# A change to a kernel

A Trainium2 kernel in raw Bass. Each change is traced through the code before it is run; then its result is given, and at the end why.

## The inputs

From the reference program:

~~~python
kernel_name = 'mk_recurrent_d1_jaxref_r4_9cc255'
~~~

The reference program's inputs, by name, type and shape:

~~~text
L0_attn_u: float32 [8, 1024, 256]
L0_attn_D: float32 [256]
L0_attn_Lambda_re: float32 [64]
L0_attn_Lambda_im: float32 [64]
L0_attn_log_dt: float32 [256]
L0_attn_W_re: float32 [256, 64]
L0_attn_W_im: float32 [256, 64]
L0_ffn_w_gate: float32 [704, 256]
L0_ffn_w_up: float32 [704, 256]
L0_ffn_w_down: float32 [256, 704]
~~~

## The kernel

This version passes the check below. Parts that the changes do not touch are left out, as marked.

~~~python
from contextlib import ExitStack
import numpy as np
import concourse.bass as bass
from concourse import mybir
F32 = mybir.dt.float32
F16 = mybir.dt.float16
BF16 = mybir.dt.bfloat16
U32 = mybir.dt.uint32
ALU = mybir.AluOpType
ACT = mybir.ActivationFunctionType
AX_X = mybir.AxisListType.X
RMAX = bass.bass_isa.ReduceOp.max
P = 128
SEQS, LSEQ, H = 8, 1024, 256
NT = SEQS * LSEQ // P
NP = NT // 2
BPS = LSEQ // P
TAPS = 128
NS = 64
I = 704
BLK = 16
NB = I // BLK
XB = H // BLK
KT = H // P
RT = (I + P - 1) // P
NC11 = 2 * I // P
G8 = 8
EPS = 1e-5
TINY = 1e-12
SHRINK = 1.0 + 2.0 ** -22
XS = 2.0 ** 11
CS = 2.0 ** 8
MAGIC = 1.5 * 2.0 ** 23
SQ = 0.15625 * 2.0 ** 22
C0 = 1.375 * 2.0 ** 22
EXPONENT = 0x7F800000
class Steps:
    def __init__(self, eng, sem):
        self.eng, self.sem, self.n = eng, sem, 0
    def mark(self, ins):
        ins.then_inc(self.sem, 1)
        self.n = self.n + 1
        return ins
    def settle(self, upto=None):
        self.eng.wait_ge(self.sem, self.n if upto is None else upto)
def after(eng, sem, value):
    if not isinstance(value, int) or value > 0:
        eng.wait_ge(sem, value)
def build(nc, u, u_rev, D, Lre, Lim, logdt, Wre, Wim, wg, wu, wd, out):
    kpad = nc.dram_tensor("kpad", (H, 2, 3 * P), F16)
    u_t = u.rearrange("s l h -> (s l) h").rearrange("(t p) h -> p t h", p=P)
    urev = u_rev.rearrange("t p h -> p t h")
    out_t = out.rearrange("s l h -> (s l) h").rearrange("(t p) h -> p t h", p=P)
    with ExitStack() as ctx:
        ctx.enter_context(nc.allow_non_contiguous_dma(reason="a small load of D"))
        def sb(name, shape, dt):
            return ctx.enter_context(nc.sbuf_tensor(name, shape, dt))
        def sem(name):
            return ctx.enter_context(nc.semaphore(name))
        xh = sb("xh", [P, H, 2, NT], F16)
        gbuf = sb("gbuf", [P, NT, H], F32)
        wgu = sb("wgu", [P, 2, KT, 2 * I], F16)
        wdh = sb("wdh", [P, NC11, H], F16)
        wdl = sb("wdl", [P, RT, H], F16)
        id16 = sb("id16", [P, P], F16)
# ... lines 66 to 71 left out
        def carve(words):
            used[0] += words
            assert used[0] <= 14336
            return work[:, used[0] - words:used[0]]
        hbuf = [carve(2 * I) for _ in range(2)]
        rbuf = carve(I)
        hilo = [carve(2 * I).bitcast(F16).rearrange("p (t c) -> p t c", t=2) for _ in range(2)]
        sg = carve(I)
        hT = [carve(I).bitcast(F16).rearrange("p (c t) -> p c t", c=NC11) for _ in range(2)]
        tpl_words = [carve(4 * 2 * P) for _ in range(2)]
        tpl = [words.bitcast(F16).rearrange("p (r c) -> p r c", c=2 * P) for words in tpl_words]
        LOOP_ONLY = used[0]
# ... lines 84 to 92 left out
        d_bf, r_f16 = rbuf.bitcast(BF16), rbuf.bitcast(F16)
        xd_bf, xr_f16 = xr.bitcast(BF16), xr.bitcast(F16)
        su = [0]
        def small(words):
            su[0] += words
            assert su[0] <= 800
            return sm[:, su[0] - words:su[0]]
        HB, XH = slice(0, 2 * NB), slice(2 * NB, 2 * NB + 2 * XB)
        bm, s_, rs, fl = (small(2 * NB + 2 * XB) for _ in range(4))
        shi, slo = small(NB + XB).bitcast(BF16), small(NB + XB).bitcast(F16)
        mt, p2, ti = small(2), small(2), small(2)
        gsc = [small(2) for _ in range(2)]
        rs_c, nm_c = small(NT), small(NT)
        fin = [carved.rearrange("p (t h) -> p t h", t=4) for carved in (tpl_words[0], tpl_words[1], xin_words, xhl_words)]
        ps = ctx.enter_context(nc.psum_tensor("ps", [P, 4096], F32))
        p_gu = ps[:, 0:2 * I]
        p_hT = ps[:, 1536:1536 + I].bitcast(F16).rearrange("p (c t) -> p c t", c=NC11)
        p_dn = ps[:, 2560:3072].rearrange("p (t h) -> p t h", t=2)
        p_cv = ps[:, 3072:3584].rearrange("p (c t) -> p c t", c=G8)
        p_xT = ps[:, 3584:4096].bitcast(F16).rearrange("p (t c k) -> p t c k", t=2, c=4)
        yv = xh[:, :, :, :].rearrange("p h a t -> p (h a t)").bitcast(F32).rearrange(
            "p (g t c) -> p g t c", g=H // G8, c=G8)
        s_small = sem("s_small")
        s_wn = sem("s_wn")
        s_d = sem("s_d")
        s_w = sem("s_w")
        s_xa = [sem(f"s_xa{i}") for i in range(4)]
        s_const = sem("s_const")
        dve_n = sem("dve_n")
        act_n = sem("act_n")
# ... lines 123 to 189 left out
        hl_v = sem("hl_v")
        hT_p = sem("hT_p")
        hT_a = sem("hT_a")
        dn_p = sem("dn_p")
        g_a = sem("g_a")
# ... lines 195 to 197 left out
        f_l = sem("f_l")
        f_out = [sem(f"f_out{i}") for i in range(4)]
        RW = RT * H
        WW = 2 * RW + 2 * I
        scr = [0]
        def scratch(words):
            scr[0] += words
            assert scr[0] <= LOOP_ONLY - 2 * H
            return work[:, scr[0] - words:scr[0]]
# ... lines 207 to 240 left out
        W_MATS = ((0, nbk), (nbk, 2 * nbk), (2 * nbk, WW // BLK))
# ... lines 242 to 249 left out
        def scaled(m):
            a, b = W_MATS[m]
            return wbk[:, a:b], wbm[:, a:b].rearrange("p (b o) -> p b o", o=1).to_broadcast([P, b - a, BLK])
        C_GATE, C_FLOOR, C_DOWN, C_CONV, C_ROUND = range(5)
# ... lines 254 to 264 left out
        NF = NT // 4
        S_CONV, S_OUT = NP // 4, NP // 4 * 3
        PEEL = 4
        FIRST = (NP - 2 - S_OUT) * 2 + 2
        @block.sync
        def _(sp):
            def load_x(p, par):
                after(sp, x_n, p - 1)
                sp.dma_start(xin[par], u_t[:, bass.ds(p * 2, 2), :]).then_inc(x_in[par], 16)
            sp.dma_start(dt, bass.AP(logdt.tensor, logdt.offset, [[0, P], [1, H]])).then_inc(s_small, 16)
            for m, w in enumerate((Lre, Lim)):
                dst = (lre, lim)[m]
                for half in range(2):
                    sp.dma_start(dst[64 * half:64 * half + 64, :], w.rearrange("(n o) -> n o", o=1)).then_inc(s_small, 16)
            for m, w in enumerate((Wre, Wim)):
                for half in range(2):
# ... lines 281 to 284 left out
            for m, w in enumerate((wg, wu)):
                base = wraw[:, m * RW:(m + 1) * RW].rearrange("p (t k) -> p t k", k=H)
                sp.dma_start(base[:, 0:RT - 1, :], w[0:(RT - 1) * P, :].rearrange("(t p) k -> p t k", p=P)).then_inc(s_w, 16)
                sp.dma_start(base[0:I - (RT - 1) * P, RT - 1, :], w[(RT - 1) * P:I, :]).then_inc(s_w, 16)
            sp.dma_start(wraw[:, 2 * RW:].rearrange("p (t i) -> p t i", t=2),
                         wd.rearrange("(t p) i -> p t i", p=P)).then_inc(s_w, 16)
            for i in range(4):
                sp.dma_start(gbuf[:, 16 * i:16 * i + 16, :], urev[:, 16 * i:16 * i + 16, :]).then_inc(s_xa[i], 16)
            for p in range(2):
                load_x(p, p)
            load_x(2, 0)
            sp.wait_ge(k_zero, 1)
            for lo in (0, 2 * P - 1):
                w = P - 1 if lo == 0 else P
                sp.dma_start(kpad.ap()[:, :, lo:lo + w].rearrange("(p a) b i -> p (a b) i", p=P),
                             zero.bitcast(F16).rearrange("p (r i) -> p r i", i=P)[:, :, 0:w]).then_inc(k_pad, 16)
            def store_filter():
                sp.wait_ge(k_split, 2)
                for part, src in enumerate((kh, kl)):
                    for a in range(8):
                        sp.dma_start(
                            bass.AP(kpad, part * 3 * P + P - 1 + 16 * a, [[6 * P, 16], [16 * 6 * P, 16], [1, 16]]),
                            src[a::8, :].rearrange("p (g b) -> p g b", b=16)).then_inc(k_dram, 16)
            def load_t(n, par):
                after(sp, cv_h, n - 1)
                sp.dma_start(tpl[par], bass.AP(kpad, n * (4 * 6 * P), [[1, P], [3 * P, 8], [1, 2 * P]])
                             ).then_inc(t_in[par], 16)
            def final_in(n, par):
                sp.dma_start(fin[par], u_t[:, bass.ds(n * 4, 4), :]).then_inc(f_in[par], 16)
            def final_out(n, par):
                sp.wait_ge(f_m, n + 1)
                sp.dma_start(out_t[:, bass.ds(n * 4, 4), :], fin[par]).then_inc(f_out[par], 16)
            def finals(n):
                for par in range(2):
                    final_out(n + par, par)
                for par in range(2):
                    sp.wait_ge(f_out[par], n * 8 + 16)
                    final_in(n + 2 + par, par)
            for it in range(PEEL):
# ... lines 324 to 346 left out
            for n in range(2):
                final_in(n, n)
            for it in range(S_OUT, NP - 1):
                if it + 3 < NP:
                    load_x(it + 3, (it + 3) % 2)
                n = 2 * (it - S_OUT)
                if it < NP - 2:
                    finals(n)
                else:
                    sp.wait_ge(x_n, NP)
                    final_in(FIRST, 2)
                    sp.wait_ge(x_tp, NP)
                    final_in(FIRST + 1, 3)
                    for par in range(2):
                        final_out(n + par, par)
            for par in range(2):
                sp.wait_ge(f_l, par + 1)
                sp.dma_start(out_t[:, 4 * (FIRST + par):4 * (FIRST + par + 1), :], fin[2 + par]).then_inc(f_out[2 + par], 16)
            for par in range(2):
                sp.wait_ge(f_out[par], 16 * (FIRST // 2))
                sp.wait_ge(f_out[2 + par], 16)
        @block.gpsimd
        def _(pool):
            own = Steps(pool, pool_n)
            nc.gpsimd.memset(dk, 0.0).then_inc(s_const, 1)
            for t in (id16[:], id32):
                own.mark(nc.gpsimd.memset(t, 0.0))
                own.settle()
                own.mark(nc.gpsimd.affine_select(out=t, in_=t, compare_op=ALU.not_equal, fill=1.0, base=0,
                                                 pattern=[[-1, P]], channel_multiplier=1))
            own.mark(nc.gpsimd.memset(flip, 0.0))
            own.settle()
            own.mark(nc.gpsimd.affine_select(out=flip, in_=flip, compare_op=ALU.not_equal, fill=1.0, base=1 - P,
# ... lines 380 to 389 left out
            pool.wait_ge(k_zero, 1)
            def h_inverse(p, par):
                pool.wait_ge(rs_ok, p + 4)
                hb = hbuf[par][:, I:2 * I].rearrange("p (j b) -> p j b", j=BLK)
                nc.gpsimd.tensor_tensor(hb, hb, rs[:, NB:2 * NB].rearrange("p (o b) -> p o b", o=1).to_broadcast([P, BLK, NB]),
                                        ALU.mult).then_inc(v_p, 1)
            def x_inverse(p):
                pool.wait_ge(rs_ok, p + 1)
                v = xn.rearrange("p (t j b) -> p t j b", t=2, j=BLK)
                sc = rs[:, XH].rearrange("p (t o b) -> p t o b", t=2, o=1).to_broadcast([P, 2, BLK, XB])
                nc.gpsimd.tensor_tensor(v, v, sc, ALU.mult).then_inc(x_v, 1)
            def x_round(p):
                pool.wait_ge(x_e, p - 1)
                nc.gpsimd.tensor_tensor(xn, xe, xn, ALU.subtract).then_inc(x_ra, 1)
                pool.wait_ge(x_ra, p - 1)
                nc.gpsimd.tensor_tensor(xr_f16, xe, xn, ALU.subtract).then_inc(x_r, 1)
            def x_parts(p, par):
                pool.wait_ge(x_r, p + 1)
                pool.wait_ge(lo_ok, p + 1)
                after(pool, x_tp, p - 1)
                r = xr_f16.rearrange("p (t j b) -> p t j b", t=2, j=BLK)
                for part, sc in enumerate((shi, slo)):
                    o = xhl[par][:, :, part * H:(part + 1) * H].rearrange("p t (j b) -> p t j b", j=BLK)
                    nc.gpsimd.tensor_tensor(
                        o, r, sc[:, XH].rearrange("p (t o b) -> p t o b", t=2, o=1).to_broadcast([P, 2, BLK, XB]),
                        ALU.mult).then_inc(x_hl, 1)
            def a_low(g):
                pool.wait_ge(a_hi, g + 1)
                nc.gpsimd.tensor_tensor(xh[:, :, 1, bass.ds(g * 4, 4)].rearrange("p h t -> p t h"),
                                        gbuf[:, bass.ds(g * 4, 4), :],
                                        xh[:, :, 0, bass.ds(g * 4, 4)].rearrange("p h t -> p t h"), ALU.subtract
                                        ).then_inc(a_lo, 1)
            def final(n, par):
                pool.wait_ge(g_a, n * 4 + 4)
                g4 = gbuf[:, bass.ds(n * 4, 4), :]
                gc = g4.rearrange("p t (g c) -> p t g c", c=G8)
                nc.gpsimd.tensor_tensor(gc, gc, yv[:, :, bass.ds(n * 4, 4), :].rearrange("p g t c -> p t g c"),
                                        ALU.mult).then_inc(f_p, 1)
                pool.wait_ge(f_p, n + 1)
                pool.wait_ge(f_in[par], (n - par) * 8 + 16)
                nc.gpsimd.tensor_tensor(fin[par], fin[par], g4, ALU.add).then_inc(f_m, 1)
            def step(it, par, x, ch, a2=False, out=False):
                if ch and not out:
                    h_inverse(it - 1, 1 - par)
                if x:
                    x_inverse(it + 2)
                if out:
                    final(2 * (it - S_OUT), 0)
                if a2:
                    x_round(it + 2)
                if x:
                    x_parts(it + 2, par)
                if a2:
                    a_low(it * 2)
                if out:
                    final(2 * (it - S_OUT) + 1, 1)
# ... lines 446 to 461 left out
            pool.wait_ge(k_af, 1)
            nc.gpsimd.memset(sd_lo[:, :, I:RT * P], 0.0).then_inc(w_pad, 1)
            pool.wait_ge(w_sc, 1)
            pool.wait_ge(w_rp, 2)
            q, sc = scaled(2)
            nc.gpsimd.tensor_tensor(q, q, sc, ALU.mult).then_inc(w_d, 1)
            x_inverse(0)
            x_parts(0, 0)
            x_inverse(1)
            x_parts(1, 1)
            for it in range(PEEL):
                step(it, it % 2, True, it >= 1, a2=True)
                if it == 0:
                    pool.wait_ge(k_max, 1)
                    nc.gpsimd.partition_all_reduce(mxo[:, 3:4], mxi[:, 3:4], P, RMAX).then_inc(k_all, 1)
            with pool.Fori(0, (S_CONV - PEEL) // 2) as q:
                for par in range(2):
                    step(q * 2 + (PEEL + par), par, True, True, a2=True)
            with pool.Fori(0, (S_OUT - S_CONV) // 2) as q:
                for par in range(2):
                    step(q * 2 + (S_CONV + par), par, True, True)
            pool.wait_ge(cv_e, H // G8)
            for it in range(S_OUT, NP + 1):
                step(it, it % 2, it < NP - 2, it >= NP - 1, out=it < NP - 1)
        @block.scalar
        def _(act):
            def a_scale(g):
                for t in range(4):
                    tile = gbuf[:, bass.ds(g * 4 + t, 1), :].rearrange("p o h -> p (o h)")
                    ins = nc.scalar.activation(tile, tile, ACT.Identity, scale=rs_c[:, bass.ds(g * 4 + t, 1)],
                                               bias=nm_c[:, bass.ds(g * 4 + t, 1)])
                ins.then_inc(a_xs, 1)
            def a_high(g, count):
                act.wait_ge(a_xs, count)
                nc.scalar.activation(xh[:, :, 0, bass.ds(g * 4, 4)].rearrange("p h t -> p t h"),
                                     gbuf[:, bass.ds(g * 4, 4), :], ACT.Copy).then_inc(a_hi, 1)
            def x_norm(p, par):
                act.wait_ge(x_in[par], (p - par) * 8 + 16)
                after(act, x_r, p)
                for t in range(2):
                    ins = nc.scalar.activation(
                        xn[:, t * H:(t + 1) * H].rearrange("p (j b) -> p b j", j=BLK),
                        xin[par][:, t, :].rearrange("p (b j) -> p b j", j=BLK), ACT.Identity,
                        scale=rstd[:, bass.ds(p * 2 + t, 1)], bias=nmr[:, bass.ds(p * 2 + t, 1)])
                ins.then_inc(x_n, 1)
            def x_square(p, plus=False):
                act.wait_ge(x_v, p + 1)
                after(act, x_hl, p * 2)
                nc.scalar.activation(xd_bf, xn, ACT.Square, scale=float(SQ ** 0.5)).then_inc(x_sq, 1)
                if plus:
                    act.wait_ge(x_sq, p + 1)
                    nc.scalar.activation(xe, xd_bf, ACT.Identity, bias=con[:, C_ROUND:C_ROUND + 1]).then_inc(x_e, 1)
            def x_copy(p, par):
                act.wait_ge(x_tp, p + 1)
                after(act, gu_p, p * 2 - 2)
                nc.scalar.copy(xT[par], p_xT).then_inc(x_tc, 1)
            def h_copy(n, par):
                act.wait_ge(hT_p, n + 1)
                after(act, dn_p, n - 1)
                nc.scalar.copy(hT[par], p_hT).then_inc(hT_a, 1)
            def silu_gate(m):
                act.wait_ge(gu_p, m + 1)
                after(act, h_v, m)
                nc.scalar.activation(sg, p_gu[:, 0:I], ACT.Silu, scale=con[:, C_GATE:C_GATE + 1]).then_inc(sg_a, 1)
            def silu_out(n, t, par):
                act.wait_ge(dn_p, n + 1)
                nc.scalar.activation(gbuf[:, bass.ds(n, 1), :].rearrange("p o h -> p (o h)"), p_dn[:, t, :], ACT.Silu,
                                     scale=gsc[par][:, t:t + 1]).then_inc(g_a, 1)
            def square(p, par):
                after(act, hl_v, p)
                for t, done in enumerate((v_v, v_p)):
                    act.wait_ge(done, p + 1)
                    nc.scalar.activation(d_bf[:, t * I:t * I + I], hbuf[par][:, t * I:t * I + I], ACT.Square,
                                         scale=float(SQ ** 0.5)).then_inc(sq_a, 1)
            def y_copy(c8):
                act.wait_ge(cv_h, c8 * 2 + 2)
                nc.scalar.activation(yv[:, bass.ds(c8, 1), :, :].rearrange("p o t c -> p (o t) c"),
                                     p_cv.rearrange("p c t -> p t c"), ACT.Copy,
                                     scale=con[:, C_CONV:C_CONV + 1]).then_inc(cv_e, 1)
            def step(it, par, xs, xt, gu, ch, td, a2=False, cv=False):
                if td:
                    h_copy(it * 2 - 4, 0)
                if a2:
                    a_scale(it * 2)
                if gu:
                    silu_gate(it * 2)
                if ch:
                    square(it - 1, 1 - par)
                if td:
                    if a2:
                        act.wait_ge(a_lo, it - 1)
                        act.wait_ge(a_lv, it - 1)
                    silu_out(it * 2 - 4, 0, par)
                if xs > 0:
                    x_square(it + 2, a2)
                if a2:
                    a_high(it * 2, it + (NT // 8 + 1))
                    a_high(it * 2 + 1, it + (NT // 8 + 1))
                if cv:
                    y_copy(it * 2 - 2 * S_CONV)
                if td:
                    h_copy(it * 2 - 3, 1)
                if gu:
                    silu_gate(it * 2 + 1)
                if xt:
                    x_copy(it + 1, 1 - par)
                if xs > 1:
                    x_norm(it + 3, 1 - par)
                if td:
                    silu_out(it * 2 - 3, 1, par)
                if cv:
                    y_copy(it * 2 - 2 * S_CONV + 1)
            act.wait_ge(s_small, 16 * 5)
            nc.scalar.activation(dt, dt, ACT.Exp).then_inc(k_exp, 1)
            nc.scalar.activation(lre, lre, ACT.Exp).then_inc(k_exp, 1)
# ... lines 577 to 603 left out
            for m in range(2):
                act.wait_ge(w_g, m + 1)
                nc.scalar.copy(gu_hi[m], gu_src[m]).then_inc(w_h, 1)
            act.wait_ge(w_d, 1)
            for k in range(2):
                nc.scalar.copy(dn_hi[k], dn_src).then_inc(w_h, 1)
            def weights_out(n0, n1):
                for n in range(n0, n1, 2):
                    act.wait_ge(w_tr, n + 1)
                    src, dst = w_out[n]
                    nc.scalar.copy(dst, src).then_inc(w_ca, 1)
            act.wait_ge(k_pad, 32)
            x_norm(1, 1)
# ... lines 617 to 630 left out
            act.wait_ge(con_ok, 1)
            with act.Fori(0, (S_OUT - S_CONV) // 2) as q:
                for par in range(2):
                    step(q * 2 + (S_CONV + par), par, 2, True, True, True, True, cv=True)
            with act.Fori(0, (NP - 4 - S_OUT) // 2) as q:
                for par in range(2):
                    step(q * 2 + (S_OUT + par), par, 2, True, True, True, True)
            step(NP - 4, 0, 2, True, True, True, True)
            step(NP - 3, 1, 1, True, True, True, True)
            step(NP - 2, 0, 0, True, True, True, True)
            step(NP - 1, 1, 0, False, True, True, True)
            step(NP, 0, 0, False, False, True, True)
            step(NP + 1, 1, 0, False, False, False, True)
        @block.vector
        def _(dve):
            own = Steps(dve, dve_n)
            V = nc.vector
            def a_low(g):
                dve.wait_ge(a_hi, g + 1)
                V.tensor_tensor(xh[:, :, 1, bass.ds(g * 4, 4)].rearrange("p h t -> p t h"),
                                gbuf[:, bass.ds(g * 4, 4), :],
                                xh[:, :, 0, bass.ds(g * 4, 4)].rearrange("p h t -> p t h"), ALU.subtract
                                ).then_inc(a_lv, 1)
            def scales(p, par, x, ch):
                cols = slice(0 if ch else 2 * NB, 2 * NB + 2 * XB if x else 2 * NB)
                if x:
                    dve.wait_ge(x_n, p + 4)
                    own.mark(V.tensor_reduce(bm[:, XH].rearrange("p (t b) -> p t b", t=2),
                                             xn.rearrange("p (t j b) -> p t b j", t=2, j=BLK),
                                             AX_X, ALU.max, apply_absolute_value=True))
                if ch:
                    dve.wait_ge(h_v, p * 2 + 2)
                    own.mark(V.tensor_reduce(bm[:, HB].rearrange("p (t b) -> p t b", t=2),
                                             hbuf[par].rearrange("p (t j b) -> p t b j", t=2, j=BLK),
                                             AX_X, ALU.max, apply_absolute_value=True))
                after(dve, x_hl, p * 2 + 6 if x else 2 * NP)
                own.settle()
                own.mark(V.scalar_tensor_tensor(rs[:, cols], bm[:, cols], SHRINK / 6.0, fl[:, cols], ALU.mult, ALU.max))
                rs_done = own.n
                own.mark(V.scalar_tensor_tensor(s_[:, cols], bm[:, cols], 1.0 / 6.0, fl[:, cols], ALU.mult, ALU.max))
                own.settle(rs_done)
                V.reciprocal(rs[:, cols], rs[:, cols]).then_inc(rs_ok, 1)
                return cols
            def h_inverse(p, par, both):
                own.settle()
                own.mark(V.tensor_reduce(mt, s_[:, HB].rearrange("p (t b) -> p t b", t=2), AX_X, ALU.max))
                dve.wait_ge(rs_ok, p + 4)
                hb = hbuf[par].rearrange("p (t j b) -> p t j b", t=2, j=BLK)
                for t, done in enumerate((v_v, v_p)[0:2 if both else 1]):
                    V.tensor_tensor(hb[:, t], hb[:, t], rs[:, NB * t:NB * t + NB].rearrange("p (o b) -> p o b", o=1)
                                    .to_broadcast([P, BLK, NB]), ALU.mult).then_inc(done, 1)
                own.settle()
                own.mark(V.tensor_scalar(p2.bitcast(U32), mt.bitcast(U32), EXPONENT, None, ALU.bitwise_and))
            def h_powers(p, par):
                own.settle()
                own.mark(V.reciprocal(ti, p2))
                after(dve, g_a, p * 2 - 2)
                own.mark(V.tensor_scalar(gsc[par], p2, con[:, C_DOWN:C_DOWN + 1], None, ALU.mult))
            def h_normalise(seen):
                own.settle(seen)
                sh = s_[:, HB].rearrange("p (t b) -> p t b", t=2)
                own.mark(V.tensor_tensor(sh, sh, ti.rearrange("p (t o) -> p t o", o=1).to_broadcast([P, 2, NB]), ALU.mult))
            def scale_hi(cols, seen):
                own.settle(seen)
                own.mark(V.tensor_scalar(shi[:, cols], s_[:, cols], XS, None, ALU.mult))
            def scale_lo(cols, seen):
                own.settle(seen)
                V.scalar_tensor_tensor(slo[:, cols], s_[:, cols], XS, shi[:, cols], ALU.mult, ALU.subtract).then_inc(lo_ok, 1)
            def x_round_a(p):
                dve.wait_ge(x_sq, p + 1)
                own.mark(V.scalar_tensor_tensor(xn, xd_bf, C0, xn, ALU.add, ALU.subtract))
            def x_round_b(seen):
                own.settle(seen)
                V.scalar_tensor_tensor(xr_f16, xd_bf, C0, xn, ALU.add, ALU.subtract).then_inc(x_r, 1)
            def h_round_a(p, par, t):
                dve.wait_ge(sq_a, p * 2 + 1 + t)
                v, d = hbuf[par][:, I * t:I * t + I], d_bf[:, I * t:I * t + I]
                own.mark(V.scalar_tensor_tensor(v, d, C0, v, ALU.add, ALU.subtract))
            def h_round_b(par, t, seen):
                own.settle(seen)
                v, d = hbuf[par][:, I * t:I * t + I], d_bf[:, I * t:I * t + I]
                own.mark(V.scalar_tensor_tensor(r_f16[:, I * t:I * t + I], d, C0, v, ALU.add, ALU.subtract))
            def x_scales(p):
                cols = scales(p - 3, 0, True, False)
                scale_hi(cols, own.n)
                scale_lo(cols, own.n)
            def x_round(p):
                x_round_a(p)
                x_round_b(own.n)
            def h_mult(m, t, par):
                dve.wait_ge(sg_a, m + 1)
                V.tensor_tensor(hbuf[par][:, t * I:(t + 1) * I], sg, p_gu[:, I:2 * I], ALU.mult).then_inc(h_v, 1)
            def h_parts(p, par):
                own.settle()
                dve.wait_ge(lo_ok, p + 4)
                after(dve, hT_p, p * 2 - 2)
                r = r_f16.rearrange("p (t j b) -> p t j b", t=2, j=BLK)
                for part, sc in enumerate((shi[:, HB], slo[:, HB])):
                    ins = V.tensor_tensor(
                        hilo[par][:, :, part * I:(part + 1) * I].rearrange("p t (j b) -> p t j b", j=BLK), r,
                        sc.rearrange("p (t o b) -> p t o b", t=2, o=1).to_broadcast([P, 2, BLK, NB]), ALU.mult)
                    own.mark(ins) if part == 0 else ins.then_inc(hl_v, 1)
            own.mark(V.memset(fl[:, XH], TINY))
            own.mark(V.memset(fl[:, HB], 0.0))
            own.mark(V.memset(wraw[64:128, RW - H:RW], 0.0))
            V.memset(wraw[64:128, 2 * RW - H:2 * RW], 0.0).then_inc(s_const, 1)
            for r, (a, b) in enumerate(((0.25, 0.0), (0.25, 0.5), (0.5, 0.75))):
                own.mark(V.memset(phi[0:64, r:r + 1], a))
                own.mark(V.memset(phi[64:128, r:r + 1], b))
            own.mark(V.memset(phi[:, 3:4], MAGIC))
            own.mark(V.memset(con[:, C_ROUND:C_ROUND + 1], C0))
            own.settle()
            dve.wait_ge(k_exp, 2)
# ... lines 744 to 766 left out
            for m, (a, b) in enumerate(W_MATS):
                ins = V.tensor_reduce(mxi[:, m:m + 1], wbm[:, a:b], AX_X, ALU.max)
                own.mark(ins) if m < 2 else ins.then_inc(w_max, 1)
            dve.wait_ge(k_wn, 1)
            V.tensor_copy(wt, ps[:, 0:512].rearrange("p (m h) -> p m h", m=2)).then_inc(k_wt, 1)
            def statistics(i):
                dve.wait_ge(s_xa[i], 16)
                for t in range(NT // 4 * i, NT // 4 * (i + 1)):
                    own.mark(V.bn_stats(stt[:, t * 6:t * 6 + 6], gbuf[:, t, :]))
# ... lines 776 to 786 left out
            own.settle()
            V.tensor_tensor(va, va, rq, ALU.add).then_inc(v_ok, 1)
            def powers(cols):
                own.mark(V.tensor_scalar(mxo[:, cols], mxo[:, cols], 1e-30, None, ALU.max))
                own.settle()
                own.mark(V.tensor_scalar(mp2[:, cols].bitcast(U32), mxo[:, cols].bitcast(U32), EXPONENT, None,
                                         ALU.bitwise_and))
                own.settle()
                own.mark(V.reciprocal(minv[:, cols], mp2[:, cols]))
# ... lines 796 to 802 left out
            for m, (a, b) in enumerate(W_MATS):
                ins = V.tensor_scalar(wbm[:, a:b], wbm[:, a:b], minv[:, m:m + 1], XS, ALU.mult, ALU.mult)
                own.mark(ins) if m < 2 else ins.then_inc(w_sc, 1)
            dve.wait_ge(q_ok, 1)
            own.mark(V.reciprocal(rq, sq0))
# ... lines 808 to 819 left out
            dve.wait_ge(rn_ok, 1)
            V.tensor_scalar(nm_c, rn_r[:, NT:2 * NT], CS, None, ALU.mult).then_inc(nm_ok, 1)
            dve.wait_ge(fl_ok, 1)
            own.mark(V.tensor_copy(rstd[:], ps[:, 0:NT]))
            V.tensor_copy(nmr[:], ps[:, NT:2 * NT]).then_inc(ln_ok, 1)
            dve.wait_ge(k_aw, 2)
            a1, a2 = uu[:, 16:24, :], uu[:, 24:32, :]
# ... lines 827 to 836 left out
            x_scales(0)
            V.scalar_tensor_tensor(up, up_d, C0, up, ALU.add, ALU.subtract).then_inc(w_r, 1)
            for m, done in enumerate((w_rp, w_r)):
                dve.wait_ge(done, 1)
                q, sc = scaled(m)
                V.tensor_tensor(q, q, sc, ALU.mult).then_inc(w_g, 1)
            x_round(0)
            dve.wait_ge(k_af, 1)
            for m, (lo, src, hi) in enumerate(((gu_lo[0], gu_src[0], gu_hi[0]), (gu_lo[1], gu_src[1], gu_hi[1]),
                                               (dn_lo, dn_src, dn_hi[0]))):
                dve.wait_ge(w_h, m + 1)
                V.tensor_tensor(lo, src, hi, ALU.subtract).then_inc(w_lo, 1)
            dve.wait_ge(w_lo, 3)
            dve.wait_ge(w_h, 4)
# ... lines 851 to 858 left out
            def weights_out(n0, n1):
                for n in range(n0, n1, 2):
                    dve.wait_ge(w_tr, n + 1)
                    src, dst = w_out[n]
                    V.tensor_copy(dst, src).then_inc(w_cp, 1)
            weights_out(0, 8)
            x_round(1)
# ... lines 866 to 868 left out
            def split_filter():
                dve.wait_ge(k_all, 1)
                powers(slice(3, 4))
                own.settle()
                V.tensor_scalar(con[:, C_CONV:C_CONV + 1], mp2[:, 3:4], 1.0 / (XS * CS), None, ALU.mult).then_inc(con_ok, 1)
                own.mark(V.tensor_scalar(kt, kt, minv[:, 3:4], XS, ALU.mult, ALU.mult))
                own.settle()
                V.tensor_copy(kh, kt).then_inc(k_split, 1)
                dve.wait_ge(k_split, 1)
                V.tensor_tensor(kl, kt, kh, ALU.subtract).then_inc(k_split, 1)
            def step(it, par, x, gu, ch, a2=False, both=False):
                p, pp = it - 1, 1 - par
                cols = scales(p, pp, x, ch)
                if ch:
                    h_inverse(p, pp, both)
                if gu:
                    h_mult(it * 2, 0, par)
                if ch:
                    h_powers(p, pp)
                    ti_done = own.n
                    h_round_a(p, pp, 0)
                    a0 = own.n
                    h_normalise(ti_done)
                s_done = own.n
                if ch:
                    h_round_a(p, pp, 1)
                    a1 = own.n
                scale_hi(cols, s_done)
                hi_done = own.n
                if x and not a2:
                    x_round_a(it + 2)
                x_done = own.n
                scale_lo(cols, hi_done)
                if ch:
                    h_round_b(pp, 0, a0)
                if x and not a2:
                    x_round_b(x_done)
                if ch:
                    h_round_b(pp, 1, a1)
                if ch:
                    h_parts(it - 1, 1 - par)
                if a2:
                    a_low(it * 2 + 1)
                if gu:
                    h_mult(it * 2 + 1, 1, par)
# ... lines 914 to 928 left out
            a2_marks = own.n - start
            def loop(s0, s1, a2, both):
                start = own.n
                per_step = a2_marks if a2 else a2_marks + 1
                with dve.Fori(0, (s1 - s0) // 2) as q:
                    for par in range(2):
                        own.n = q * (2 * per_step) + (start + par * per_step)
                        step(q * 2 + (s0 + par), par, True, True, True, a2, both)
                own.n = start + per_step * (s1 - s0)
            loop(PEEL, S_CONV, True, False)
            loop(S_CONV, S_OUT, False, False)
            loop(S_OUT, NP - 2, False, True)
            step(NP - 2, 0, False, True, True, both=True)
            step(NP - 1, 1, False, True, True)
            step(NP, 0, False, False, True)
            dve.wait_ge(cv_e, H // G8)
            for par in range(2):
                n = FIRST + par
                dve.wait_ge(g_a, 4 * n + 4)
                g4 = gbuf[:, 4 * n:4 * n + 4, :]
                gc = g4.rearrange("p t (g c) -> p t g c", c=G8)
                own.mark(V.tensor_tensor(gc, gc, yv[:, :, 4 * n:4 * n + 4, :].rearrange("p g t c -> p t g c"), ALU.mult))
                own.settle()
                dve.wait_ge(f_in[2 + par], 16)
                V.tensor_tensor(fin[2 + par], fin[2 + par], g4, ALU.add).then_inc(f_l, 1)
        @block.tensor
        def _(pe):
            T = nc.tensor
            pe.wait_ge(s_wn, 16 * 4)
            pe.wait_ge(k_zero, 1)
            for m in range(2):
                for t in range(2):
                    last = T.transpose(ps[:, 256 * m + 128 * t:256 * m + 128 * t + 128], wn[:, m, t, :], id32)
            last.then_inc(k_wn, 1)
            pe.wait_ge(rn_ok, 1)
            pe.wait_ge(k_wt, 1)
            T.matmul(ps[:, 0:2 * NT], flip, rn_r, start=True, stop=True).then_inc(fl_ok, 1)
            pe.wait_ge(k_af, 1)
            pe.wait_ge(ln_ok, 1)
            for g in range(16):
                last = T.matmul(ps[:, 256 * g:256 * g + 256],
                                amat[:, 16 * g:16 * g + 16, :].rearrange("p h a -> p (h a)"),
                                fmat[:, 16 * g:16 * g + 16, :].rearrange("p h b -> p (h b)"), start=True, stop=True)
                if g % 4 == 3:
                    last.then_inc(k_mm, 1)
            pe.wait_ge(k_free, 4)
            for n in range(8):
                mat, part, k = n // 4, n // 2 % 2, n % 2
                pe.wait_ge(w_lo, mat + 1)
                src = (st_hi, st_lo)[part].rearrange("p (m t k c) -> p m t k c", m=2, t=RT, k=KT)
                dst = ps[:, 512 * n:512 * n + I // 2].bitcast(F16)
                for t in range(RT):
                    w = min(P, I - t * P)
                    last = T.transpose(dst[:, t * P:t * P + w], src[0:w, mat, t, k, :], id16[0:w, 0:w])
                last.then_inc(w_tr, 1)
            pe.wait_ge(w_lo, 3)
            pe.wait_ge(w_pad, 1)
            for n in range(5):
                sem_out, count = (w_ca, n // 2 + 1) if n % 2 else (w_cp, n // 2 + 1)
                pe.wait_ge(sem_out, count)
                src, c0, chunks = (sd_hi, 4 * n, NC11) if n < 3 else (sd_lo, 4 * (n - 3), RT)
                dst = ps[:, 512 * n:512 * n + 512].bitcast(F16).rearrange("p (c h) -> p c h", h=H)
                for c in range(c0, min(c0 + 4, chunks)):
                    for t in range(2):
                        last = T.transpose(dst[:, c - c0, t * P:t * P + P], src[:, t, c * P:c * P + P], id16[:])
                last.then_inc(w_tr, 1)
            pe.wait_ge(w_cp, 7)
            pe.wait_ge(w_ca, 6)
            def x_transpose(p, par):
                pe.wait_ge(x_hl, p * 2 + 2)
                after(pe, x_tc, p)
                for t in range(2):
                    for c in range(4):
                        last = T.transpose(p_xT[:, t, c, :], xhl[par][:, t, c * P:c * P + P], id16[:])
                last.then_inc(x_tp, 1)
            def gate_up(m, t, par, first):
                if first is not None:
                    pe.wait_ge(x_tc, first)
                after(pe, h_v, m)
                spans = [(0, 512), (512, 1024), (1024, 2 * I)]
                todo = [(0, 0), (0, 1), (1, 0), (1, 1), (2, 0), (3, 0)]
                for n, (c, part) in enumerate(todo):
                    for a, b in spans:
                        last = T.matmul(p_gu[:, a:b], xT[par][:, t, c, :], wgu[:, part, c % 2, a:b],
                                        start=(n == 0), stop=(n == len(todo) - 1))
                last.then_inc(gu_p, 1)
            def h_transpose(n, t, par):
                after(pe, hT_a, n)
                for c in range(NC11):
                    last = T.transpose(p_hT[:, c, :], hilo[par][:, t, c * P:c * P + P], id16[:])
                last.then_inc(hT_p, 1)
            def down(n, t):
                pe.wait_ge(hT_a, n + 1)
                after(pe, g_a, n - 1)
                for c in range(NC11):
                    T.matmul(p_dn[:, t, :], hT[t][:, c, :], wdh[:, c, :], start=(c == 0), stop=False)
                for c in range(RT):
                    last = T.matmul(p_dn[:, t, :], hT[t][:, c, :], wdl[:, c, :], start=False, stop=(c == RT - 1))
                last.then_inc(dn_p, 1)
            def conv(c8, half):
                pe.wait_ge(t_in[half], c8 * 16 + 16)
                if half == 0:
                    after(pe, cv_e, c8)
                for c in range(4):
                    col = xh[:, bass.ds(c8 * 8 + 4 * half + c, 1), :, :].rearrange("p o a t -> p (o a) t")
                    dst = p_cv[:, 4 * half + c, :]
                    dst1 = dst.rearrange("p (s b) -> p s b", b=BPS)[:, :, 1:BPS]
                    for n, (tp, xp) in enumerate(((0, 0), (0, 1), (1, 0))):
                        T.matmul(dst, tpl[half][:, 2 * c + tp, 0:P], col[:, xp, :],
                                 start=(n == 0), stop=False)
                    for n, (tp, xp) in enumerate(((0, 0), (0, 1), (1, 0))):
                        before = col[:, xp, :].rearrange("p (s b) -> p s b", b=BPS)[:, :, 0:BPS - 1]
                        last = T.matmul(dst1, tpl[half][:, 2 * c + tp, P:2 * P], before, start=False, stop=(n == 2))
                last.then_inc(cv_h, 1)
            def step(it, par, x, gu, td, cv=False):
                if td:
                    pe.wait_ge(hl_v, it - 1)
                    h_transpose(it * 2 - 4, 0, par)
                if gu:
                    gate_up(it * 2, 0, par, it + 1)
                if td:
                    down(it * 2 - 4, 0)
                if cv:
                    pe.wait_ge(a_lo, NT // 8)
                    pe.wait_ge(a_lv, NT // 8)
                    conv(it * 2 - 2 * S_CONV, 0)
                    conv(it * 2 - 2 * S_CONV, 1)
                if td:
                    h_transpose(it * 2 - 3, 1, par)
                if x:
                    x_transpose(it + 1, 1 - par)
                if gu:
                    gate_up(it * 2 + 1, 1, par, None)
                if td:
                    down(it * 2 - 3, 1)
                if cv:
                    conv(it * 2 - 2 * S_CONV + 1, 0)
                    conv(it * 2 - 2 * S_CONV + 1, 1)
            x_transpose(0, 0)
            for it in range(PEEL):
                step(it, it % 2, True, True, it >= 2)
            with pe.Fori(0, (S_CONV - PEEL) // 2) as q:
                for par in range(2):
                    step(q * 2 + (PEEL + par), par, True, True, True)
            with pe.Fori(0, (S_OUT - S_CONV) // 2) as q:
                for par in range(2):
                    step(q * 2 + (S_CONV + par), par, True, True, True, True)
            with pe.Fori(0, (NP - 2 - S_OUT) // 2) as q:
                for par in range(2):
                    step(q * 2 + (S_OUT + par), par, True, True, True)
            step(NP - 2, 0, True, True, True)
            step(NP - 1, 1, False, True, True)
            step(NP, 0, False, False, True)
            step(NP + 1, 1, False, False, True)
_INS = ["L0_attn_u", "L0_attn_D", "L0_attn_Lambda_re", "L0_attn_Lambda_im", "L0_attn_log_dt", "L0_attn_W_re",
        "L0_attn_W_im", "L0_ffn_w_gate", "L0_ffn_w_up", "L0_ffn_w_down"]
def kernel(**inputs):
    import concourse.bacc as bacc
    from concourse.bass_utils import run_bass_kernel_spmd
    nc = bacc.Bacc("TRN2", target_bir_lowering=False, num_devices=1)
    arrays, args = {}, []
    for name in _INS:
        a = np.ascontiguousarray(inputs[name])
        arrays[name] = a
        args.append(nc.dram_tensor(name, a.shape, mybir.dt.from_np(a.dtype), kind="ExternalInput").ap())
    rev = np.ascontiguousarray(arrays[_INS[0]].reshape(NT, P, H)[:, ::-1])
    arrays["u_rev"] = rev
    args.insert(1, nc.dram_tensor("u_rev", rev.shape, F32, kind="ExternalInput").ap())
    out = nc.dram_tensor("out", (SEQS, LSEQ, H), F32, kind="ExternalOutput").ap()
    build(nc, *args, out)
    r = run_bass_kernel_spmd(nc, [arrays], core_ids=[0])
    return r.results[0]["out"]
~~~

## The check

Each version is built for the chip and then run in the instruction-level simulator with its race detector on. The run must end, and the outputs must be finite and agree with the reference within bounds. A version can fail by a data race, a semaphore race, a deadlock, NaN or inf, wrong values, a read of memory that it has not written, or a refusal by the build. The simulator fills memory that was never written with NaN and refuses most reads of bytes that still belong to an earlier tile.

## Change 1, to the kernel above

~~~diff
--- before.py
+++ after.py
@@ -107,6 +107,8 @@
         ps = ctx.enter_context(nc.psum_tensor("ps", [P, 4096], F32))
         p_gu = ps[:, 0:2 * I]
         p_hT = ps[:, 1536:1536 + I].bitcast(F16).rearrange("p (c t) -> p c t", c=NC11)
+        p_hT2 = ps[:, 0:I].bitcast(F16).rearrange("p (c t) -> p c t", c=NC11)
+        p_dn2 = ps[:, 3072:3072 + H]
         p_dn = ps[:, 2560:3072].rearrange("p (t h) -> p t h", t=2)
         p_cv = ps[:, 3072:3584].rearrange("p (c t) -> p c t", c=G8)
         p_xT = ps[:, 3584:4096].bitcast(F16).rearrange("p (t c k) -> p t c k", t=2, c=4)
@@ -359,12 +361,13 @@
                     final_in(FIRST + 1, 3)
                     for par in range(2):
                         final_out(n + par, par)
-            for par in range(2):
-                sp.wait_ge(f_l, par + 1)
-                sp.dma_start(out_t[:, 4 * (FIRST + par):4 * (FIRST + par + 1), :], fin[2 + par]).then_inc(f_out[2 + par], 16)
+            for n, (par, t0, t1) in enumerate(((0, 0, 4), (1, 0, 3), (1, 3, 4))):
+                sp.wait_ge(f_l, n + 1)
+                tile = 4 * (FIRST + par)
+                sp.dma_start(out_t[:, tile + t0:tile + t1, :], fin[2 + par][:, t0:t1, :]).then_inc(f_out[2 + par], 16)
             for par in range(2):
                 sp.wait_ge(f_out[par], 16 * (FIRST // 2))
-                sp.wait_ge(f_out[2 + par], 16)
+                sp.wait_ge(f_out[2 + par], 16 * (par + 1))
         @block.gpsimd
         def _(pool):
             own = Steps(pool, pool_n)
@@ -481,8 +484,8 @@
                 for par in range(2):
                     step(q * 2 + (S_CONV + par), par, True, True)
             pool.wait_ge(cv_e, H // G8)
-            for it in range(S_OUT, NP + 1):
-                step(it, it % 2, it < NP - 2, it >= NP - 1, out=it < NP - 1)
+            for it in range(S_OUT, NP):
+                step(it, it % 2, it < NP - 2, it == NP - 1, out=it < NP - 1)
         @block.scalar
         def _(act):
             def a_scale(g):
@@ -515,17 +518,18 @@
                 act.wait_ge(x_tp, p + 1)
                 after(act, gu_p, p * 2 - 2)
                 nc.scalar.copy(xT[par], p_xT).then_inc(x_tc, 1)
-            def h_copy(n, par):
+            def h_copy(n, par, src=p_hT):
                 act.wait_ge(hT_p, n + 1)
                 after(act, dn_p, n - 1)
-                nc.scalar.copy(hT[par], p_hT).then_inc(hT_a, 1)
+                nc.scalar.copy(hT[par], src).then_inc(hT_a, 1)
             def silu_gate(m):
                 act.wait_ge(gu_p, m + 1)
                 after(act, h_v, m)
                 nc.scalar.activation(sg, p_gu[:, 0:I], ACT.Silu, scale=con[:, C_GATE:C_GATE + 1]).then_inc(sg_a, 1)
-            def silu_out(n, t, par):
+            def silu_out(n, t, par, src=None):
                 act.wait_ge(dn_p, n + 1)
-                nc.scalar.activation(gbuf[:, bass.ds(n, 1), :].rearrange("p o h -> p (o h)"), p_dn[:, t, :], ACT.Silu,
+                nc.scalar.activation(gbuf[:, bass.ds(n, 1), :].rearrange("p o h -> p (o h)"),
+                                     p_dn[:, t, :] if src is None else src, ACT.Silu,
                                      scale=gsc[par][:, t:t + 1]).then_inc(g_a, 1)
             def square(p, par):
                 after(act, hl_v, p)
@@ -554,13 +558,13 @@
                     silu_out(it * 2 - 4, 0, par)
                 if xs > 0:
                     x_square(it + 2, a2)
-                if a2:
-                    a_high(it * 2, it + (NT // 8 + 1))
-                    a_high(it * 2 + 1, it + (NT // 8 + 1))
                 if cv:
                     y_copy(it * 2 - 2 * S_CONV)
                 if td:
                     h_copy(it * 2 - 3, 1)
+                if a2:
+                    a_high(it * 2, it + (NT // 8 + 1))
+                    a_high(it * 2 + 1, it + (NT // 8 + 1))
                 if gu:
                     silu_gate(it * 2 + 1)
                 if xt:
@@ -640,7 +644,10 @@
             step(NP - 2, 0, 0, True, True, True, True)
             step(NP - 1, 1, 0, False, True, True, True)
             step(NP, 0, 0, False, False, True, True)
-            step(NP + 1, 1, 0, False, False, False, True)
+            for t in range(2):
+                h_copy(NT - 2 + t, t, (p_hT, p_hT2)[t])
+            for t in range(2):
+                silu_out(NT - 2 + t, t, 1, (None, p_dn2)[t])
         @block.vector
         def _(dve):
             own = Steps(dve, dve_n)
@@ -720,15 +727,17 @@
             def h_mult(m, t, par):
                 dve.wait_ge(sg_a, m + 1)
                 V.tensor_tensor(hbuf[par][:, t * I:(t + 1) * I], sg, p_gu[:, I:2 * I], ALU.mult).then_inc(h_v, 1)
-            def h_parts(p, par):
+            def h_parts(p, par, only=(0, 1)):
                 own.settle()
                 dve.wait_ge(lo_ok, p + 4)
                 after(dve, hT_p, p * 2 - 2)
-                r = r_f16.rearrange("p (t j b) -> p t j b", t=2, j=BLK)
+                t0, t1 = only[0], only[-1] + 1
+                r = r_f16.rearrange("p (t j b) -> p t j b", t=2, j=BLK)[:, t0:t1]
                 for part, sc in enumerate((shi[:, HB], slo[:, HB])):
+                    sc = sc.rearrange("p (t o b) -> p t o b", t=2, o=1)[:, t0:t1]
                     ins = V.tensor_tensor(
-                        hilo[par][:, :, part * I:(part + 1) * I].rearrange("p t (j b) -> p t j b", j=BLK), r,
-                        sc.rearrange("p (t o b) -> p t o b", t=2, o=1).to_broadcast([P, 2, BLK, NB]), ALU.mult)
+                        hilo[par][:, t0:t1, part * I:(part + 1) * I].rearrange("p t (j b) -> p t j b", j=BLK), r,
+                        sc.to_broadcast([P, t1 - t0, BLK, NB]), ALU.mult)
                     own.mark(ins) if part == 0 else ins.then_inc(hl_v, 1)
             own.mark(V.memset(fl[:, XH], TINY))
             own.mark(V.memset(fl[:, HB], 0.0))
@@ -940,17 +949,27 @@
             loop(S_OUT, NP - 2, False, True)
             step(NP - 2, 0, False, True, True, both=True)
             step(NP - 1, 1, False, True, True)
-            step(NP, 0, False, False, True)
+            p, par = NP - 1, 1
+            scales(p, par, False, True)
+            h_inverse(p, par, True)
+            h_powers(p, par)
+            h_normalise(own.n)
+            scale_hi(HB, own.n)
+            scale_lo(HB, own.n)
+            for t in range(2):
+                h_round_a(p, par, t)
+                h_round_b(par, t, own.n)
+                h_parts(p, par, (t,))
             dve.wait_ge(cv_e, H // G8)
-            for par in range(2):
-                n = FIRST + par
-                dve.wait_ge(g_a, 4 * n + 4)
-                g4 = gbuf[:, 4 * n:4 * n + 4, :]
+            for par, t0, t1 in ((0, 0, 4), (1, 0, 3), (1, 3, 4)):
+                tiles = slice(4 * (FIRST + par) + t0, 4 * (FIRST + par) + t1)
+                dve.wait_ge(g_a, tiles.stop)
+                g4 = gbuf[:, tiles, :]
                 gc = g4.rearrange("p t (g c) -> p t g c", c=G8)
-                own.mark(V.tensor_tensor(gc, gc, yv[:, :, 4 * n:4 * n + 4, :].rearrange("p g t c -> p t g c"), ALU.mult))
+                own.mark(V.tensor_tensor(gc, gc, yv[:, :, tiles, :].rearrange("p g t c -> p t g c"), ALU.mult))
                 own.settle()
                 dve.wait_ge(f_in[2 + par], 16)
-                V.tensor_tensor(fin[2 + par], fin[2 + par], g4, ALU.add).then_inc(f_l, 1)
+                V.tensor_tensor(fin[2 + par][:, t0:t1, :], fin[2 + par][:, t0:t1, :], g4, ALU.add).then_inc(f_l, 1)
         @block.tensor
         def _(pe):
             T = nc.tensor
@@ -1012,18 +1031,20 @@
                         last = T.matmul(p_gu[:, a:b], xT[par][:, t, c, :], wgu[:, part, c % 2, a:b],
                                         start=(n == 0), stop=(n == len(todo) - 1))
                 last.then_inc(gu_p, 1)
-            def h_transpose(n, t, par):
-                after(pe, hT_a, n)
+            def h_transpose(n, t, par, dst=p_hT):
+                after(pe, hT_a, n if dst is p_hT else n - 1)
                 for c in range(NC11):
-                    last = T.transpose(p_hT[:, c, :], hilo[par][:, t, c * P:c * P + P], id16[:])
+                    last = T.transpose(dst[:, c, :], hilo[par][:, t, c * P:c * P + P], id16[:])
                 last.then_inc(hT_p, 1)
-            def down(n, t):
+            def down(n, t, dst=None):
+                dst = p_dn[:, t, :] if dst is None else dst
                 pe.wait_ge(hT_a, n + 1)
-                after(pe, g_a, n - 1)
+                if dst is not p_dn2:
+                    after(pe, g_a, n - 1)
                 for c in range(NC11):
-                    T.matmul(p_dn[:, t, :], hT[t][:, c, :], wdh[:, c, :], start=(c == 0), stop=False)
+                    T.matmul(dst, hT[t][:, c, :], wdh[:, c, :], start=(c == 0), stop=False)
                 for c in range(RT):
-                    last = T.matmul(p_dn[:, t, :], hT[t][:, c, :], wdl[:, c, :], start=False, stop=(c == RT - 1))
+                    last = T.matmul(dst, hT[t][:, c, :], wdl[:, c, :], start=False, stop=(c == RT - 1))
                 last.then_inc(dn_p, 1)
             def conv(c8, half):
                 pe.wait_ge(t_in[half], c8 * 16 + 16)
@@ -1079,7 +1100,11 @@
             step(NP - 2, 0, True, True, True)
             step(NP - 1, 1, False, True, True)
             step(NP, 0, False, False, True)
-            step(NP + 1, 1, False, False, True)
+            for t in range(2):
+                pe.wait_ge(hl_v, NP + t)
+                h_transpose(NT - 2 + t, t, 1, (p_hT, p_hT2)[t])
+            for t in range(2):
+                down(NT - 2 + t, t, (None, p_dn2)[t])
 _INS = ["L0_attn_u", "L0_attn_D", "L0_attn_Lambda_re", "L0_attn_Lambda_im", "L0_attn_log_dt", "L0_attn_W_re",
         "L0_attn_W_im", "L0_ffn_w_gate", "L0_ffn_w_up", "L0_ffn_w_down"]
 def kernel(**inputs):
~~~

### Trace

1. Hunks in diff order (NP=32, NT=64, S_CONV=8, S_OUT=24, FIRST=14, H/G8=32).
   - New PSUM views: `p_hT2` = words 0..703 (banks 0, 1), and `p_dn2` = words 3072..3327 (bank 6).
   - SP tail: three output stores on `f_l` 1, 2, 3; final wait on `f_out[3]` becomes 32.
   - Pool: last trip `it`=32 removed, with its `h_inverse(31, 1)`.
   - ACT: `h_copy` and `silu_out` take a source; `a_high` moves after `h_copy(it*2-3)`; `step(NP+1)` becomes two copies, then two silus.
   - DVE: `h_parts` takes `only`; `step(NP)` is unrolled in a new order with `h_inverse(..., True)`; three final groups.
   - PE: `h_transpose` and `down` take a destination; the tail does both transposes, then both downs.

2. Does `p_hT2` overwrite live `p_gu` data? Readers of banks 0 to 2 are `silu_gate(63)` (ACT) and `h_mult(63)` (DVE). `h_mult(63)` waits `sg_a`>=64, so the silu is over. `scales(31)` waits `dve.wait_ge(h_v, p*2+2)`=64 before anything that leads to `hl_v`. PE waits `hl_v`>=33 before `h_transpose(63, 1, 1, p_hT2)`. Both readers precede the write, and so does PE's own `gate_up(63)`. Each chunk is 128 fp16 = 64 words, so no transpose straddles a bank; 11 chunks fill all 704 words that `h_copy` reads.

3. Count of `hl_v`: p=0..30 gives 31, and then `h_parts(31,1,(0,))` makes 32 and `(1,)` makes 33. PE waits 32 for t=0 and 33 for t=1. The first transpose reads `hilo[1][:,0]` while DVE may write `hilo[1][:,1]`; these bytes are disjoint. Part 0 carries only a `dve_n` mark, but `hl_v` sits on part 1, issued later on a strict FIFO engine queue, and it fires on that instruction's completion. `after(dve, hT_p, 60)` covers the old transposes 58 and 59 of `hilo[1]`.

4. Is `hT_a` >= n-1 enough for transpose 63? Its destination is not `p_hT`, so `h_copy(62)` may still be reading banks 3 and 4 while PE writes banks 0 and 1. No shared bank. Transpose 62 waits `hT_a`>=62, so `h_copy(61)` has left `p_hT`. `h_copy(62)` into `hT[0]` waits `dn_p`>=61 (down 60 done), and `h_copy(63)` into `hT[1]` waits `dn_p`>=62 (down 61 done).

5. `down(62)`: writes `p_dn[:,0]`, bank 5, after `hT_a`>=63 and `g_a`>=61. `silu_out(61)` reads the same bank's other half; is it finished? It is issued before `h_copy(62)` on ACT, whose queue is strict FIFO, and `hT_a`=63 comes from that copy. Closed.

6. `down(63)`: writes `p_dn2`, bank 6, with no `g_a` wait. The last reader of bank 6 is `y_copy(31)`, in ACT step 23. Pool waits `cv_e`>=32 before step 24, whose `x_parts(26)` raises `x_hl`; PE's `x_transpose(26)` waits on that. So the read is ordered well before `down(63)`. `silu_out(62)` then reads bank 5 while PE writes bank 6, and `silu_out(63)` waits `dn_p`>=64. The first matmul has `start=True` and the group is alone in its bank. The test `dst is not p_dn2` sees the same object that the caller passes, so it holds as intended.

7. DVE tail. `scales(31,1,False,True)` has cols 0..2*NB = `HB`, and `x_hl`>=64 is reached by 32 `x_parts`. `rs_ok` becomes 35, which `h_inverse` waits for. Does rewriting `rs` race with Pool's `h_inverse(30)`? DVE step 31 passed `sq_a`>=62, and ACT's second square waited for `v_p`>=31, which that Pool instruction raised. Closed.

8. `v_p` now gets its 32nd increment from DVE. Can it stand in for Pool's 31st? The chain of step 7 puts Pool's 31st before DVE's, so ACT's wait for 31 cannot be met by the wrong one. ACT `square(31)` finds `v_v`=32 and `v_p`=32. Pool trip 31 still has `ch` true and does `h_inverse(30)`, with `out` false.

9. `scale_lo` moved ahead of `h_round_a`. Before, the `sq_a`>=63 wait (behind ACT's `hl_v`>=31) stood between the old `h_parts(30)` part 1, which reads `slo` and carries no `dve_n` mark, and the new write of `slo`. Is the write now loose? `h_mult(63)` is issued after `h_parts(30)` in DVE step 31, and `scales(31)` waits `h_v`>=64. In-order completion makes this cover the read of `slo`. The `shi` read is marked and settled. The suspicion closes on `dve.wait_ge(h_v, p * 2 + 2)`.

10. Rounding per half: `d_bf` and `r_f16` share `rbuf` with equal 2-byte positions. `h_round_b` t=0 writes halves 0..703, while ACT may be writing 704..1407; disjoint. `h_round_b` settles on the mark of `h_round_a`. `h_parts` then settles all marks and waits `lo_ok`>=35 (3 from `x_scales`, 32 from steps and tail). `h_round_a` t=1 waits `sq_a`>=64. `h_normalise(own.n)` settles past `ti` and `gsc`. `h_powers` waits `g_a`>=60, so `gsc[1]` is free of silus 58 and 59.

11. Shapes in `h_parts`: `sc` becomes [P,1,1,NB] for one half, broadcast to [P,1,BLK,NB]; `r` and the output match. The default `(0,1)` gives 0:2 and the old pattern. Marks per call stay at one, so the loop constants `a2_marks` and `per_step` hold; the tail comes after them.

12. Moved `a_high`. Could ACT deadlock at `h_copy(2it-3)` while DVE waits for `a_hi`? For it=4: the copy needs `hT_p`>=6, from PE `h_transpose(5)`, after `gate_up(8)` (`h_v`>=8, the end of DVE step 3, and `x_tc`>=5 from ACT step 3) and `down(4)` (`hT_a`>=5, already copied in this ACT step; `g_a`>=3). None needs `a_hi` of step 4. Trip 7 has the same relations; trips 0 and 1 have no `td`. DVE's `a_low` precedes `h_mult(2it+1)`, and ACT's `a_high` still precedes `silu_gate(2it+1)`. Of `a_lo` and `a_lv`, `silu_out(2it-4)` asks only for >=it-1, raised in previous steps. No cycle.

13. Final groups: tiles 56..59, 60..62, 63, with `g_a`>=60, 63, 64. ACT's last silus depend only on PE, and every DVE input to them was issued earlier. Each product is settled before its add, and `f_in[3]`>=16 covers the whole load. `silu_out(63)` writes a tile outside 60..62.

14. SP: stores follow `f_l` 1, 2, 3 and cover `fin[3]` as 0:3 and 3:4, to tiles 60..62 and 63. Two DMAs share `f_out[3]`. The Trainium skill's DMA page warns against partial counts with two in flight, but the only wait is for the full 32, and it comes last. `f_out[2]` gets 16. The add of tile 63 and the store of tiles 60..62 touch different bytes of `fin[3]`.

15. PE/ACT/DVE tail liveness: DVE needs `sq_a` 63 and 64 from ACT step 32; ACT step 32 needs transposes and downs 60 and 61, in PE step 32; then `hl_v` 32 and 33 let PE do both transposes, ACT both copies, PE both downs. No back edge.

16. Nothing found fails. The riskiest new accesses are `scale_lo` ahead of the `sq_a` wait, closed by `h_v`>=64, and `p_dn2` in the convolution's bank, closed by the `cv_e`, `x_hl` chain. The residual risk is in the detector's view of those indirect orders. The forecast is a pass.

Verdict before the run: it passes the check (chance of passing: 91 in 100).

### Result

The version passed the check.

## Why change 1 passed

A near version failed with a data race:

~~~text
PsumBankConflict: PSUM bank conflict (core 0): Activation READ(ps) and the earlier PE WRITE(ps) both use PSUM bank 5, partitions 0-31, and nothing orders them: the earlier instruction is PE instruction #4839 and engine Activation is only synchronized with PE instructions through #4822.
Prior Instruction I-5364 :  PE Matmult out=[dt.float32@ps_set+2816:[[4096, 128], [1, 256]]] in=[dt.float16@wdl_set+1280:[[1536, 128], [1, 256]], dt.float16@work_set+16128:[[28672, 128], [1, 128]]] start_tensor_calc=False stop_tensor_calc=True tile_size=(128, 128) tile_position=(0, 0)  update:S[dn_p]++1
[cut]
~~~

From that version to this one:

~~~diff
--- before.py
+++ after.py
@@ -109,4 +109,5 @@
         p_hT = ps[:, 1536:1536 + I].bitcast(F16).rearrange("p (c t) -> p c t", c=NC11)
         p_hT2 = ps[:, 0:I].bitcast(F16).rearrange("p (c t) -> p c t", c=NC11)
+        p_dn2 = ps[:, 3072:3072 + H]
         p_dn = ps[:, 2560:3072].rearrange("p (t h) -> p t h", t=2)
         p_cv = ps[:, 3072:3584].rearrange("p (c t) -> p c t", c=G8)
@@ -526,7 +527,8 @@
                 after(act, h_v, m)
                 nc.scalar.activation(sg, p_gu[:, 0:I], ACT.Silu, scale=con[:, C_GATE:C_GATE + 1]).then_inc(sg_a, 1)
-            def silu_out(n, t, par):
+            def silu_out(n, t, par, src=None):
                 act.wait_ge(dn_p, n + 1)
-                nc.scalar.activation(gbuf[:, bass.ds(n, 1), :].rearrange("p o h -> p (o h)"), p_dn[:, t, :], ACT.Silu,
+                nc.scalar.activation(gbuf[:, bass.ds(n, 1), :].rearrange("p o h -> p (o h)"),
+                                     p_dn[:, t, :] if src is None else src, ACT.Silu,
                                      scale=gsc[par][:, t:t + 1]).then_inc(g_a, 1)
             def square(p, par):
@@ -646,5 +648,5 @@
                 h_copy(NT - 2 + t, t, (p_hT, p_hT2)[t])
             for t in range(2):
-                silu_out(NT - 2 + t, t, 1)
+                silu_out(NT - 2 + t, t, 1, (None, p_dn2)[t])
         @block.vector
         def _(dve):
@@ -1035,11 +1037,13 @@
                     last = T.transpose(dst[:, c, :], hilo[par][:, t, c * P:c * P + P], id16[:])
                 last.then_inc(hT_p, 1)
-            def down(n, t):
+            def down(n, t, dst=None):
+                dst = p_dn[:, t, :] if dst is None else dst
                 pe.wait_ge(hT_a, n + 1)
-                after(pe, g_a, n - 1)
+                if dst is not p_dn2:
+                    after(pe, g_a, n - 1)
                 for c in range(NC11):
-                    T.matmul(p_dn[:, t, :], hT[t][:, c, :], wdh[:, c, :], start=(c == 0), stop=False)
+                    T.matmul(dst, hT[t][:, c, :], wdh[:, c, :], start=(c == 0), stop=False)
                 for c in range(RT):
-                    last = T.matmul(p_dn[:, t, :], hT[t][:, c, :], wdl[:, c, :], start=False, stop=(c == RT - 1))
+                    last = T.matmul(dst, hT[t][:, c, :], wdl[:, c, :], start=False, stop=(c == RT - 1))
                 last.then_inc(dn_p, 1)
             def conv(c8, half):
@@ -1101,5 +1105,5 @@
                 h_transpose(NT - 2 + t, t, 1, (p_hT, p_hT2)[t])
             for t in range(2):
-                down(NT - 2 + t, t)
+                down(NT - 2 + t, t, (None, p_dn2)[t])
 _INS = ["L0_attn_u", "L0_attn_D", "L0_attn_Lambda_re", "L0_attn_Lambda_im", "L0_attn_log_dt", "L0_attn_W_re",
         "L0_attn_W_im", "L0_ffn_w_gate", "L0_ffn_w_up", "L0_ffn_w_down"]
~~~

The place most easily broken is the tail. There ACT issues both `h_copy` calls before both `silu_out` calls, and PE issues `down(62)` and `down(63)` back to back. The old tail issued `silu_out(62)` before `h_copy(63)` on ACT. `pe.wait_ge(hT_a, n + 1)` (64) in `down(63)` therefore also implied that the read of `p_dn[:, 0]` was over. With the copies first, `hT_a` 64 says nothing about that silu, and the near version's `after(pe, g_a, n - 1)` asks only for 62.

The near run shows the result. The PE write at word 2816 is `p_dn[:, 1]`, 256 words into bank 5, by the last matmul of `down(63)`. Its #4839 minus #4822 is 17, the 11 + 6 matmuls of one `down`. ACT's wait `dn_p` >= 63 thus reaches only the end of `down(62)`. The ACT read is likely `silu_out(62)`.

`p_dn2 = ps[:, 3072:3072 + H]` moves the second result to bank 6. Its last earlier reader, `y_copy(31)`, is ordered by Pool's `cv_e` wait and then `x_hl`. The deciding rule, stated by the message and the Trainium skill's PSUM page, is that two engines must be ordered per bank and quadrant; disjoint columns do not help.

On a chip. No chip run of this version is shown, and a pass in the simulator leaves that open.

The trace in hindsight. The forecast was right. Steps 5 and 6 decided it: `p_dn` is read in bank 5 while PE writes `p_dn2` in bank 6, and the older bank 6 read is closed through `cv_e` and `x_hl`. Step 10 is false in "3 from x_scales, 32 from steps and tail": `scales(p - 3, ...)` serves x blocks 0 and 1 before step 0 serves block 2, so it is 2, plus 32 steps and 1 tail call, 33; the total of 35 stands. The DVE and ACT peel calls are left out, so step 10's count and step 12's "trips 0 and 1 have no `td`" rest partly on inference. In the simulator the result settles the doubts over `slo`, `v_p` and the moved `a_high`.

To carry over. When a tail is reordered so that copies come before the reads that used to sit between them, recheck which semaphore still orders each PSUM read against the next matmul in the same bank, even where the columns are disjoint.
